# A change to a kernel

A Trainium2 kernel in raw Bass. Each change is traced through the code before it is run; then its result is given, and at the end why.

## The inputs

The reference program's inputs, by name, type and shape:

~~~text
x: float32 [8, 512, 256]
cond_1024: float32 [8, 256]
L0_cond_router_W: float32 [512, 8]
L0_cond_router_bias: float32 [8]
L0_cond_w1: float32 [256, 512]
L0_cond_w3: float32 [256, 512]
L0_cond_w2: float32 [512, 256]
L0_cond_W1e: float32 [8, 256, 256]
L0_cond_W2e: float32 [8, 256, 256]
L1_cond_Wxz: float32 [256, 256]
L1_cond_bxz: float32 [256]
L1_cond_Whz: float32 [256, 256]
L1_cond_bhz: float32 [256]
L1_cond_Wxr: float32 [256, 256]
L1_cond_bxr: float32 [256]
L1_cond_Whr: float32 [256, 256]
L1_cond_bhr: float32 [256]
L1_cond_Wxh: float32 [256, 256]
L1_cond_bxh: float32 [256]
L1_cond_Whh: float32 [256, 256]
L1_cond_bhh: float32 [256]
L1_cond_Whq: float32 [256, 256]
L1_cond_bhq: float32 [256]
~~~

## The kernel

This version passes the check below. Parts that the changes do not touch are left out, as marked.

~~~python
import concourse.bass as bass
from concourse import mybir
from contextlib import ExitStack
def moe_then_gru(nc, x, cond, router_w, router_b, w1, w3, w2, we1, we2,
                 wxz, bxz, whz, bhz, wxr, bxr, whr, bhr, wxh, bxh, whh, bhh, whq, bhq, out):
    F32 = mybir.dt.float32
    F32R = mybir.dt.float32r
    ALU = mybir.AluOpType
    ACT = mybir.ActivationFunctionType
    AX = mybir.AxisListType
    B, T, C = x.shape
    P = 128
    TS = P // B
    NT = T // TS
    KC = C // P
    HS = w1.shape[1]
    NE = we1.shape[0]
    HE = we1.shape[2]
    NSH = HS // P
    NUP = NSH + NE
    NDN = 1 + NE
    NG = 4
    GW = C // NG
    Q = 32
    NI = GW // Q
    GATES = 3
    RW = GATES * GW
    PAIR = 2 * P
    HRING = 3
    TOP_K = 2
    SHARE = 1.0 / (1 + TOP_K)
    HALF = TS // 2
    ctx = ExitStack()
    with ctx:
        def sb(name, shape, dtype=F32):
            return ctx.enter_context(nc.sbuf_tensor(name, shape, dtype))
        def sem(name):
            return ctx.enter_context(nc.semaphore(name))
        x_all = sb("x_all", [P, NT, C])
# ... lines 40 to 57 left out
        wqT = sb("wqT", [P, NI, C])
        bias_rows = sb("bias_rows", [P, NG, RW])
        bias_q = sb("bias_q", [P, C])
# ... lines 61 to 81 left out
        we1_raw = late_x.rearrange("p (e k h) -> p e k h", e=NE, k=KC)
        first_sig = x_all[:, NT // 2 - 4:NT // 2, :].rearrange("p n c -> p (n c)").rearrange("p (u t) -> p u t", u=NSH)
        late_xT = xT_all[:, NT // 2:, :, :].rearrange("p n k t -> p (n k t)")
        x_blocks = xT_all[:, 8:10, :, :]
        w1_raw, w3_raw = (late_xT[:, KC * HS * (2 + i):KC * HS * (3 + i)].rearrange("p (k h) -> p k h", k=KC) for i in range(2))
        bias_h = late_xT[:, 0:NG * RW].rearrange("p (j c) -> p j c", j=NG)
        spent = gru_raw[:, :, :, :].rearrange("p r o c -> p (r o c)")
        xs = spent[:, 0:TS * RW].rearrange("p (t c) -> p t c", t=TS)
        spent = spent[:, TS * RW:]
        later_sig = spent[:, 0:NSH * PAIR].rearrange("p (u t) -> p u t", u=NSH)
        spent = spent[:, NSH * PAIR:]
        xproj = spent[:, 0:NG * RW].rearrange("p (j c) -> p j c", j=NG)
        y_bias, y_out = (spent[:, NG * RW + i * C:NG * RW + (i + 1) * C] for i in range(2))
        yst = spent[:, NG * RW + 2 * C:NG * RW + 3 * C].rearrange("p (i t) -> p i t", i=NI)
        h0_rows = sb("h0_rows", [P, NI, Q])
        t_r = sb("t_r", [P, NI, Q])
        t_z = sb("t_z", [P, NI, Q])
        a_row = sb("a_row", [P, NI, Q])
        t_h = sb("t_h", [P, NI, Q])
        t_rT = sb("t_rT", [P, NI, Q])
        rhT = sb("rhT", [P, NI, B])
        h0T = sb("h0T", [P, NI, Q])
        factors = sb("factors", [P, NI, Q, 2])
        terms = sb("terms", [P, NI, Q, 2])
        hist = sb("hist", [P, TS, NI, B, 2])
        r_bank = ctx.enter_context(nc.psum_tensor("r_bank", [P, 512], F32))
        zc_bank = ctx.enter_context(nc.psum_tensor("zc_bank", [P, 512], F32))
        up_ps = [ctx.enter_context(nc.psum_tensor(f"up_ps{i}", [P, 512], F32)) for i in range(2)]
        dn_ps = [ctx.enter_context(nc.psum_tensor(f"dn_ps{i}", [P, 512], F32)) for i in range(2)]
        misc = ctx.enter_context(nc.psum_tensor("misc", [P, 512], F32))
        aux = ctx.enter_context(nc.psum_tensor("aux", [P, 512], F32))
        r_ps, z_ps, c_ps = r_bank[:, 0:GW], zc_bank[:, 0:GW], zc_bank[:, GW:2 * GW]
        tr_ps = [r_bank, zc_bank]
        by_group = nc.dram_tensor("gate_inputs_by_group", [NG, P, RW], F32, kind="Internal").ap()
# ... lines 116 to 147 left out
        x1T_done = sem("x1T_done")
# ... lines 149 to 164 left out
        hT_ready = sem("hT_ready")
# ... lines 166 to 170 left out
        th_ready = sem("th_ready")
        trT_done = sem("trT_done")
        a_ready = sem("a_ready")
        aT_done = sem("aT_done")
        thT_done = sem("thT_done")
        rhT_ready = sem("rhT_ready")
        yst_ready = sem("yst_ready")
        y_done = sem("y_done")
        kept_busy = sem("kept_busy")
        y_bias_done = sem("y_bias_done")
        y_ready = sem("y_ready")
        out_stored = sem("out_stored")
        EARLY = 4
        WEIGHTS = [(0, "x", 0), (2, "x", 1), (4, "x", 2), (1, "h", 0), (3, "h", 1), (5, "h", 2), (6, "q", 0)]
        WSCALE = {"x": [1.0, 1.0, 1.0], "h": [1.0, 1.0, 0.5], "q": [1.0]}
        HEAD_TR = [("x", 0), ("x", 1), ("cond", 0)]
        ROUND_TR = [[], [], [("w", 0), ("w", 1)], [("w", 2), ("w", 3)], [("w", 4), ("w", 5)], [("w", 6)], [], []]
        FEW = 2
        GROUPS = HEAD_TR + sum(ROUND_TR, [])
        NTR = len(GROUPS)
        WEIGHTS_DONE = GROUPS.index(("w", len(WEIGHTS) - 1)) + 1
# ... lines 192 to 194 left out
        LDR, LDG = 16 * 3, 16 * 7
        LDB = 16 * (2 * GATES + 1)
        COLS = [slice(i * GW, (i + 1) * GW) for i in range(GATES)]
        def in_round(e):
            sizes = [len(HEAD_TR)] + [len(r) for r in ROUND_TR]
            return range(sum(sizes[:e + 1]), sum(sizes[:e + 2]))
# ... lines 201 to 214 left out
        def sig(p):
            return first_sig if p == 0 else later_sig
        UNITS = [~0, ~1, ~2, ~3] + list(range(NE))
        NGR = 1 + NE
        UP_MM = 2 * KC * 3
        SPAN = 2 * TS
        FIRST_STEP = 6
        FIRST_R = SPAN - FIRST_STEP - TS
        NPAIR = NT // 2
        PIECES = 2
        PCOLS = GATES * C // PIECES
# ... lines 226 to 242 left out
        def chunks_of(g):
            return NSH if g == 0 else HE // P
        def in_slots(kind, i, tile, count):
            return [(kind, i, tile, part, 0, 2) for part in range(count)]
        HALVES = [(g, tile, k, h) for g in range(NGR - 1) for tile in range(2) for k in range(chunks_of(g)) for h in range(2)]
# ... lines 248 to 262 left out
        ADD2 = {0: [(NE, -2)], 6: [(NE, -1)], 14: [(0, 0)], 15: [(0, 1)], 17: [(1, 0)], 18: [(1, 1)], 19: [(2, 0)], 21: [(2, 1)], 23: [(3, 0)],
                24: [(3, 1)], 25: [(4, 0)], 26: [(4, 1)], 27: [(5, 0)], 28: [(5, 1)], 29: [(6, 0)], 30: [(6, 1)], 31: [(7, 0), (7, 1)]}
        UP_ACT2 = {3: 0, 6: 1, 8: 2, 10: 3, 13: 4, 15: 5, 18: 6, 20: 7, 23: 8, 25: 9, 27: 10, 31: 11}
        X1_EVEN2, X1_ODD2 = 1, 7
        SILU1 = {4: 0, 7: 1, 9: 2, 12: 3}
        HIDDEN2 = {4: 0, 7: 1, 9: 2, 12: 3}
        HEAD_UNITS = [u for r, u in SILU1.items() if r < FIRST_R]
        BIAS2 = {3: (0, -2), 5: (1, -2), 10: (0, -1), 11: (1, -1)}
        FINISH2 = {2: -4, 22: -3}
        RESIDUAL1 = {3: -4, 23: -3}
        X_HIGH2, X_LOW2 = 14, 16
        LATE_XT2 = {8: 0, 13: 1}
        LOGITS2 = {11: (0, 0), 12: (0, 1), 15: (1, 0), 17: (1, 1)}
        BASE1, TANH1 = 18, 19
        ROUTE_AHEAD1 = [r for r in range(20, SPAN) if r != 23]
        ROUTE1 = [0, 1, 2, 5, 6, 8, 10, 11, 13, 14, 15, 16, 17]
        LATE_LOADS = NG * 2 * KC + 1
        def place_xT(t):
            return t if t < EARLY else EARLY + t % 4
        def pair_xT(p):
            at = place_xT(2 * p)
            return xT_all[:, at:at + 2, :, :].rearrange("p n k t -> p (n k t)")
        def turn(t, g):
            return 2 * (NGR * (t // 2) + g) + t % 2
        def place_of(n, s):
            sp = s + TS * ((n + 1) % 2)
            return (n + 1) // 2 + (sp >= FIRST_STEP), (sp - FIRST_STEP) % SPAN
        def stages(n):
            return 0 <= n < NT, 0 <= n + 1 < NT, 0 <= n - 1 < NT
        def x1_bank(t):
            return misc if t % 2 == 0 else aux
        def iterations(body):
            for n in range(NT + 1):
                body(n, *stages(n))
        block = ctx.enter_context(nc.Block())
        @block.sync
        def _(sp):
            def load_x(i, tiles):
                for n in range(tiles.start, tiles.stop):
                    sp.dma_start(x_all[:, n, :], x[:, n * TS:(n + 1) * TS, :]).then_inc(ld_x[i], 16)
            def load_gru(r):
                sp.dma_start(raw[r][:, :, :], gru_w[r].rearrange("(o p) c -> p o c", p=P)).then_inc(ld_gru, 16)
            load_x(0, slice(0, 2))
            sp.dma_start(w1_raw, w1.rearrange("(k p) h -> p k h", p=P)).then_inc(ld_w13[0], 16)
            sp.dma_start(w3_raw, w3.rearrange("(k p) h -> p k h", p=P)).then_inc(ld_w13[1], 16)
# ... lines 308 to 321 left out
            for gate in range(GATES):
                for dst, src in ((bias_rows, gate_bx[gate]), (bias_h, gate_bh[gate])):
                    sp.dma_start(dst[:, :, COLS[gate]], src.rearrange("(a j n) -> a j n", a=1, j=NG)
                                 .to_broadcast([P, NG, GW])).then_inc(ld_bias, 16)
            sp.dma_start(bias_q[:, :], bhq.rearrange("(a c) -> a c", a=1).to_broadcast([P, C])).then_inc(ld_bias, 16)
            def load_late(t):
                for j in range(NG):
                    for b in range(2):
                        for k in range(KC):
                            src = x[b::2, t * TS:(t + 1) * TS, k * P + Q * j:k * P + Q * (j + 1)].rearrange("i t c -> t i c")
                            sp.dma_start(x_blocks[Q * j + TS * b:Q * j + TS * (b + 1), t % 2, k, :]
                                         .rearrange("t (i c) -> t i c", i=NG), src).then_inc(ld_late[t % 2], 16)
                sp.dma_start(x_all[:, t, :], x[:, t * TS:(t + 1) * TS, :]).then_inc(ld_late[t % 2], 16)
            load_late(EARLY)
            load_late(EARLY + 1)
            def store_inputs(t, q):
                groups = slice(q * NG // PIECES, (q + 1) * NG // PIECES)
                sp.wait_ge(xp_ready, PIECES * t + q + 1)
                sp.dma_start(by_group[groups, :, :].rearrange("j p c -> p j c"), xproj[:, groups, :]).then_inc(xp_stored[q], 16)
            def gate_rows(q, half, done):
                for j in range(q * NG // PIECES, (q + 1) * NG // PIECES):
                    src = by_group[j, :, :].rearrange("(b t) c -> b t c", b=B)[:, half * HALF:(half + 1) * HALF, :]
                    sp.dma_start(xs[Q * j:Q * j + B, half * HALF:(half + 1) * HALF, :], src).then_inc(done, 16)
            for q in range(PIECES):
                store_inputs(0, q)
            sp.wait_ge(xs_zeroed, 1)
            for q in range(PIECES):
                sp.wait_ge(xp_stored[q], 16)
                gate_rows(q, 0, xs_first)
            for q in range(PIECES):
                gate_rows(q, 1, xs_second)
            sp.wait_ge(shared_ready, NSH)
            sp.wait_ge(we1_split, NE)
            def store_out(t):
                sp.wait_ge(y_ready, t + 1)
                sp.dma_start(out[:, t * TS:(t + 1) * TS, :], y_out[:, :]).then_inc(out_stored, 16)
            def body(n, scan, proj, outs):
                if n % 2 == 0 and n > 0:
                    store_out(n - 2)
                if proj:
                    sp.wait_ge(xs_second, 16 * NG * (n + 1))
                    for q in range(PIECES):
                        store_inputs(n + 1, q)
                    sp.wait_ge(seeded_zc, TS * n + HALF)
                    for q in range(PIECES):
                        sp.wait_ge(xp_stored[q], 16 * (n + 2))
                        gate_rows(q, 0, xs_first)
                if n % 2 == 0 and n > 0:
                    store_out(n - 1)
                if proj:
                    sp.wait_ge(seeded_zc, TS * (n + 1))
                    for q in range(PIECES):
                        gate_rows(q, 1, xs_second)
                if n % 2 == 0 and n + EARLY + 2 < NT:
                    sp.wait_ge(late_xT_ready, n + 2)
                    load_late(n + EARLY + 2)
                    load_late(n + EARLY + 3)
            iterations(body)
            sp.wait_ge(out_stored, 16 * NT)
        @block.gpsimd
        def _(pool):
            pool.memset(h0_rows[:, :, :], 0.0).then_inc(ident0, 1)
            pool.memset(ident[:, :], 0.0).then_inc(ident0, 1)
            pool.wait_ge(ident0, 2)
            pool.affine_select(out=ident[:, :], in_=ident[:, :], compare_op=ALU.not_equal, fill=1.0, base=0,
                               pattern=[[-1, P]], channel_multiplier=1).then_inc(ident_ready, 1)
            for e in range(NE):
                pool.memset(rank[:, e:e + 1], float(NE - e)).then_inc(ident0, 1)
            pool.memset(zeros[:, :], 0.0).then_inc(ident0, 1)
            pool.memset(factors[:, :, :, :], 0.0).then_inc(ident0, 1)
            pool.wait_ge(ident0, 2 + NE + 2)
            pool.drain().then_inc(consts_ready, 1)
            pool.wait_ge(ld_gru, LDG)
            for r, w in ordered.items():
                for o in range(KC):
                    pool.tensor_copy(w[:, o, :].rearrange("p (i j c) -> p i j c", i=NI, j=NG),
                                     raw[r][:, o, :].rearrange("p (j i c) -> p i j c", j=NG, i=NI)).then_inc(ordered_done, 1)
            pool.wait_ge(tr_done, WEIGHTS_DONE)
            pool.memset(xs, 0.0).then_inc(xs_zeroed, 1)
        @block.scalar
        def _(act):
            def take(m):
                act.wait_ge(tr_done, m + 1)
                dst, src, s = evacuate(m)
                act.activation(dst, src, ACT.Copy, scale=s).then_inc(tr_act, 1)
            def take_round(e):
                for m in in_round(e):
                    if m % 2 == 0:
                        take(m)
            def score_tanh(i, tiles):
                act.wait_ge(logits_ready, i + 1)
                act.activation(score[:, tiles, :], logits[:, tiles, :], ACT.Tanh, scale=0.5).then_inc(score_ready, 1)
            def consume_up(p, place):
                u, ps = UNITS[place], up_ps[place % 2]
                act.wait_ge(up_done, len(UNITS) * p + place + 1)
                if u < 0:
                    act.activation(sig(p)[:, ~u, :], ps[:, 0:PAIR], ACT.Tanh, scale=0.5).then_inc(sig_done, 1)
                else:
                    if u >= HRING:
                        act.wait_ge(dn_done, turn(2 * p + 1, u - HRING + 1) + 1)
                    elif p > 0:
                        act.wait_ge(dn_done, turn(2 * p - 1, (u - NE) % HRING + NE - HRING + 1) + 1)
                    act.activation(hid_e[:, u % HRING, :, :].rearrange("p k t -> p (k t)"), ps[:, 0:2 * PAIR], ACT.Gelu)\
                       .then_inc(gelu_ready, 1)
            def split_x(p):
                if p > 1:
                    act.wait_ge(up_done, len(UNITS) * (p - 1))
                elif p == 0:
                    act.wait_ge(tr_act, 1)
                else:
                    act.wait_ge(tr_dve, 1)
                act.activation(x_high[:, p % 2, :, :, :].rearrange("p n k t -> p (n k t)"),
                               pair_xT(p), ACT.Copy).then_inc(x_high_ready, 1)
            def split_w13():
                for half in range(2):
                    cols = slice(half * HS // 2, (half + 1) * HS // 2)
                    for i, (raw_w, high) in enumerate(((w1_raw, w1_high), (w3_raw, w3_high))):
                        act.wait_ge(ld_w13[i], 16)
                        act.activation(high[:, :, cols], raw_w[:, :, cols], ACT.Copy).then_inc(w13_high_ready, 1)
            def split_we1(e):
                act.wait_ge(ld_we1[e >= FEW], 16)
                act.activation(we1_high[:, e, :, :], we1_raw[:, e, :, :], ACT.Copy).then_inc(we1_high_ready, 1)
            def seed_r(n, s):
                if (n, s) == (0, 0):
                    act.wait_ge(bits_set, 2)
                else:
                    act.wait_ge(tr_ready, NI * (TS * n + s))
                act.activation(r_ps, xs[:, s, 0:GW], ACT.Copy).then_inc(seeded_r, 1)
            def seed_zc(n, s):
                if (n, s) == (0, 0):
                    act.wait_ge(bits_set, 2)
                else:
                    act.wait_ge(th_ready, NI * (TS * n + s))
                act.activation(zc_bank[:, 0:2 * GW], xs[:, s, GW:RW], ACT.Copy).then_inc(seeded_zc, 1)
            def keep_states(t):
                act.wait_ge(hT_ready, NI * (TS * (t + 1) + 1))
                if t > 0:
                    act.wait_ge(y_done, t)
                act.activation(yst[:, :, :].rearrange("p i (b t) -> p i b t", b=B),
                               hist[:, :, :, :, 1].rearrange("p t i b -> p i b t"), ACT.Copy).then_inc(yst_ready, 1)
            def copy_x1T(t):
                act.wait_ge(x1T_done, t + 1)
                act.activation(x1T[:, t % 2, :, :].rearrange("p k t -> p (k t)"), x1_bank(t)[:, 0:C], ACT.Copy).then_inc(x1T_ready[1], 1)
            take(0)
            split_x(0)
            split_w13()
            consume_up(0, 0)
            consume_up(0, 1)
            take(2)
            split_we1(0)
# ... lines 472 to 483 left out
            for u in HEAD_UNITS:
                if u == 2:
                    copy_x1T(1)
                consume_up(1, u)
            act.wait_ge(xs_first, 16 * NG)
            seed_r(0, 0)
            seed_zc(0, 0)
            def body(n, scan, proj, outs):
                for s in range(TS):
                    p, r = place_of(n, s)
                    last = s + 1 == TS
                    after = (n, s + 1) if scan and not last else (n + 1, 0) if proj and last else None
                    if scan:
                        for i in range(NI):
                            if i == 0:
                                act.wait_ge(r_done, TS * n + s + 1)
                            act.activation(t_r[:, i, :], r_ps[:, i * Q:(i + 1) * Q], ACT.Tanh, scale=0.5).then_inc(tr_ready, 1)
                        act.wait_ge(z_done, TS * n + s + 1)
                        act.activation(t_z[:, :, :].rearrange("p i q -> p (i q)"), z_ps, ACT.Tanh, scale=0.5).then_inc(tz_ready, 1)
                    if after:
                        if s + 1 == HALF:
                            act.wait_ge(xs_second, 16 * NG * (n + 1))
                        if last:
                            act.wait_ge(xs_first, 16 * NG * (n + 2))
                        seed_r(*after)
                    if scan:
                        act.wait_ge(tz_ready, TS * n + s + 1)
                        act.activation(a_row[:, :, :], t_z[:, :, :], ACT.Copy, bias=0.5, scale=-0.5).then_inc(a_ready, 1)
                    if outs and s == 0:
                        keep_states(n - 1)
                    if EARLY <= 2 * p + 2 < NT and r == TANH1:
                        score_tanh(p, slice(2 * p + 2, 2 * p + 4))
                    if scan:
                        for i in range(NI):
                            if i == 0:
                                act.wait_ge(c_done, TS * n + s + 1)
                            act.activation(t_h[:, i, :], c_ps[:, i * Q:(i + 1) * Q], ACT.Tanh, scale=-1.0).then_inc(th_ready, 1)
                    if after:
                        seed_zc(*after)
                    if 0 <= p < NPAIR and r in UP_ACT2:
                        consume_up(p, UP_ACT2[r])
                    if 0 < p + 1 < NPAIR and r == X_HIGH2:
                        split_x(p + 1)
                    if 0 < p <= NPAIR and r == X1_ODD2:
                        copy_x1T(2 * p - 1)
            iterations(body)
        @block.vector
        def _(dve):
            chain = [0]
            def link(ins):
                chain[0] += 1
                ins.then_inc(dve_setup, 1)
                dve.wait_ge(dve_setup, chain[0])
            def over_tiles(a, tiles):
                return a.rearrange("p (a e) -> p a e", a=1).to_broadcast([P, tiles.stop - tiles.start, NE])
            def over_experts(a):
                return a.rearrange("p (n a) -> p n a", a=1).to_broadcast([P, a.shape[-1], NE])
            def take(m):
                dve.wait_ge(tr_done, m + 1)
                dst, src, s = evacuate(m)
                dve.tensor_scalar(dst, src, s, None, ALU.mult).then_inc(tr_dve, 1)
            def take_round(e):
                for m in in_round(e):
                    if m % 2 == 1:
                        take(m)
            def add_base(i, tiles):
                dve.wait_ge(logits_done, i + 1)
                dve.tensor_tensor(logits[:, tiles, :], misc[:, 0:(tiles.stop - tiles.start) * NE].rearrange("p (n e) -> p n e", e=NE),
                                  over_tiles(rbase[:, :], tiles), ALU.add).then_inc(logits_ready, 1)
            def score_tiles(tiles):
                dve.wait_ge(consts_ready, 1)
                dve.wait_ge(score_ready, max(tiles.start // 2, 1))
                link(dve.tensor_scalar(score[:, tiles, :], score[:, tiles, :], 0.5, 0.5, ALU.mult, ALU.add))
            def select(tiles):
                link(dve.tensor_tensor(sel[:, tiles, :], score[:, tiles, :], over_tiles(rbias[:, :], tiles), ALU.add))
            def find_best(tiles, first):
                return [lambda: link(dve.tensor_reduce(best[:, tiles], sel[:, tiles, :], AX.X, ALU.max)),
                        lambda: link(dve.tensor_tensor(hit[:, tiles, :], sel[:, tiles, :], over_experts(best[:, tiles]), ALU.is_equal)),
                        lambda: link(dve.tensor_tensor(hit[:, tiles, :], hit[:, tiles, :], over_tiles(rank[:, :], tiles), ALU.mult)),
                        lambda: link(dve.tensor_reduce(best[:, tiles], hit[:, tiles, :], AX.X, ALU.max)),
                        lambda: link(dve.tensor_tensor(first[:, tiles, :], hit[:, tiles, :], over_experts(best[:, tiles]), ALU.is_equal))]
            def route(tiles):
                def no_first():
                    link(dve.scalar_tensor_tensor(sel[:, tiles, :], mask[:, tiles, :], -1e30, sel[:, tiles, :], ALU.mult, ALU.add))
                def shares():
                    link(dve.scalar_tensor_tensor(rden[:, tiles], rden[:, tiles], SHARE, okay[:, tiles], ALU.mult, ALU.mult))
                def gates():
                    dve.tensor_tensor(gates_all[:, tiles, :], score[:, tiles, :], mask[:, tiles, :], ALU.add).then_inc(gates_ready, 1)
                return [lambda: score_tiles(tiles), lambda: select(tiles), *find_best(tiles, mask), no_first,
                        *find_best(tiles, first),
# ... lines 574 to 582 left out
            def gate_biases():
                dve.wait_ge(ld_bias, LDB)
                for gate in range(GATES):
                    dve.tensor_tensor(bias_rows[:, :, COLS[gate]], bias_rows[:, :, COLS[gate]], bias_h[:, :, COLS[gate]], ALU.add).then_inc(bias_ready, 1)
            def shared_silu(p, u):
                dve.wait_ge(sig_done, NSH * p + u + 1)
                dve.scalar_tensor_tensor(sig(p)[:, u, :], sig(p)[:, u, :], 1.0, up_ps[u % 2][:, 0:PAIR], ALU.add, ALU.mult)\
                   .then_inc(silu_done, 1)
            def shared_hidden(p, u):
                dve.wait_ge(silu_done, NSH * p + u + 1)
                dve.tensor_tensor(hid[:, u, :], sig(p)[:, u, :], up_ps[u % 2][:, PAIR:2 * PAIR], ALU.mult).then_inc(shared_ready, 1)
            def split_x(p):
                dve.wait_ge(x_high_ready, p + 1)
                if p > 1:
                    dve.wait_ge(up_done, len(UNITS) * (p - 1))
                dve.tensor_tensor(x_low[:, p % 2, :, :, :].rearrange("p n k t -> p (n k t)"),
                                  pair_xT(p),
                                  x_high[:, p % 2, :, :, :].rearrange("p n k t -> p (n k t)").bitcast(F32), ALU.subtract)\
                   .then_inc(x_split, 1)
            def split_w13():
                for half in range(2):
                    cols = slice(half * HS // 2, (half + 1) * HS // 2)
                    for i, (low, raw_w, high) in enumerate(((w1_low, w1_raw, w1_high), (w3_low, w3_raw, w3_high))):
                        dve.wait_ge(w13_high_ready, 2 * half + i + 1)
                        dve.tensor_tensor(low[:, :, cols], raw_w[:, :, cols], high[:, :, cols].bitcast(F32), ALU.subtract).then_inc(w13_split, 1)
            def split_we1(e):
                dve.wait_ge(we1_high_ready, e + 1)
                dve.tensor_tensor(we1_low[:, e, :, :], we1_raw[:, e, :, :], we1_high[:, e, :, :].bitcast(F32), ALU.subtract)\
                   .then_inc(we1_split, 1)
            def accumulate(t, g):
                dve.wait_ge(dn_done, turn(t, g) + 1)
                if g > 0:
                    dve.wait_ge(acc_done, turn(t, g - 1) + 1)
                if g == 1 and t % 2 == 0:
                    dve.wait_ge(gates_ready, max(t // 2, 1))
                dve.scalar_tensor_tensor(x_all[:, t, :], dn_ps[t % 2][:, 0:C],
                                         0.5 * SHARE if g == 0 else gates_all[:, t, g - 1:g],
                                         x_all[:, t, :], ALU.mult, ALU.add).then_inc(acc_done, 1)
            def add_bias(t, q):
                dve.wait_ge(xp_done, PIECES * t + q + 1)
                if t > 0:
                    dve.wait_ge(xp_stored[q], 16 * t)
                elif q == 0:
                    dve.wait_ge(bias_ready, GATES)
                cols = slice(q * PCOLS, (q + 1) * PCOLS)
                dve.tensor_tensor(xproj[:, :, :].rearrange("p j c -> p (j c)")[:, cols], dn_ps[q][:, 0:PCOLS],
                                  bias_rows[:, :, :].rearrange("p j c -> p (j c)")[:, cols], ALU.add).then_inc(xp_ready, 1)
            def copy_x1T(t):
                dve.wait_ge(x1T_done, t + 1)
                dve.tensor_copy(x1T[:, t % 2, :, :].rearrange("p k t -> p (k t)"), x1_bank(t)[:, 0:C]).then_inc(x1T_ready[0], 1)
            def finish_out(t):
                dve.wait_ge(y_done, t + 1)
                if t > 0:
                    dve.wait_ge(y_ready, t)
                dve.tensor_tensor(y_bias[:, :], aux[:, 0:C], bias_q[:, :], ALU.add).then_inc(y_bias_done, 1)
            def add_x1(t):
                dve.wait_ge(y_bias_done, t + 1)
                if t > 0:
                    dve.wait_ge(out_stored, 16 * t)
                dve.tensor_tensor(y_out[:, :], y_bias[:, :], x_all[:, t, :], ALU.add).then_inc(y_ready, 1)
            def shared(p, u):
                shared_silu(p, u)
                shared_hidden(p, u)
            def late_xT(t):
                dve.wait_ge(ld_late[t % 2], 16 * LATE_LOADS * ((t - EARLY) // 2 + 1))
                dve.transpose(xT_all[:, place_xT(t), :, :].rearrange("p k t -> p (k t)"),
                              x_blocks[:, t % 2, :, :].rearrange("p k t -> p (k t)")).then_inc(late_xT_ready, 1)
            split_x(0)
            split_w13()
# ... lines 652 to 670 left out
            for e in range(2, NE):
# ... lines 672 to 678 left out
                if e == 5:
                    dve.wait_ge(ld_h0, 16 * NG)
                    link(dve.transpose(h0T[:, :, :].rearrange("p i q -> p (i q)"), h0_rows[:, :, :].rearrange("p i q -> p (i q)")))
                    for i in range(NI):
                        dve.tensor_copy(hist[:, TS - 1, i, :, 1], h0T[:, i, 0:B]).then_inc(hT_ready, 1)
                if e == NE - 2:
                    split_x(1)
# ... lines 686 to 696 left out
            def late_routing(p, r):
                if r == BASE1 and EARLY <= 2 * p + 2 < NT:
                    add_base(p, slice(2 * p + 2, 2 * p + 4))
                if r in ROUTE_AHEAD1:
                    first_tile, at = 2 * p + 2, ROUTE_AHEAD1.index(r)
                elif r in ROUTE1:
                    first_tile, at = 2 * p, len(ROUTE_AHEAD1) + ROUTE1.index(r)
                else:
                    return
                if EARLY <= first_tile < NT:
                    ops = route(slice(first_tile, first_tile + 2))
                    assert len(ops) == len(ROUTE_AHEAD1) + len(ROUTE1)
                    ops[at]()
            def body(n, scan, proj, outs):
                for s in range(TS):
                    old = hist[:, (s - 1) % TS, :, :, 1]
                    g = NI * (TS * n + s)
                    p, r = place_of(n, s)
                    if scan:
                        for i in range(NI):
                            dve.wait_ge(tr_ready, g + i + 1)
                            dve.transpose(t_rT[:, i, :], t_r[:, i, :]).then_inc(trT_done, 1)
                        for i in range(NI):
                            dve.wait_ge(trT_done, g + i + 1)
                            dve.scalar_tensor_tensor(rhT[:, i, :], t_rT[:, i, 0:B], 1.0, old[:, i, :], ALU.add, ALU.mult)\
                               .then_inc(rhT_ready, 1)
                        dve.wait_ge(a_ready, TS * n + s + 1)
                        dve.transpose(factors[:, :, :, 1].rearrange("p i q -> p (i q)"), a_row[:, :, :].rearrange("p i q -> p (i q)"))\
                           .then_inc(aT_done, 1)
                    if 0 <= p < NPAIR and r in SILU1:
                        shared_silu(p, SILU1[r])
                    if r in RESIDUAL1 and 0 <= 2 * p + RESIDUAL1[r] < NT:
                        add_x1(2 * p + RESIDUAL1[r])
                    late_routing(p, r)
                    if scan:
                        dve.wait_ge(aT_done, TS * n + s + 1)
                        dve.scalar_tensor_tensor(terms[:, :, 0:B, 1], factors[:, :, 0:B, 1], 1.0, old, ALU.subtract, ALU.mult)
                        for i in range(NI):
                            dve.wait_ge(th_ready, g + i + 1)
                            dve.transpose(terms[:, i, :, 0], t_h[:, i, :]).then_inc(thT_done, 1)
                        for i in range(NI):
                            dve.wait_ge(thT_done, g + i + 1)
                            dve.tensor_tensor_scan(hist[:, s, i, :, :].rearrange("p b e -> p (b e)"),
                                                   factors[:, i, 0:B, :].rearrange("p b e -> p (b e)"),
                                                   terms[:, i, 0:B, :].rearrange("p b e -> p (b e)"),
                                                   0.0, ALU.mult, ALU.subtract).then_inc(hT_ready, 1)
                    if 0 <= p < NPAIR and r in HIDDEN2:
                        shared_hidden(p, HIDDEN2[r])
                    for group, tile in ADD2.get(r, ()):
                        if 0 <= 2 * p + tile < NT:
                            accumulate(2 * p + tile, group)
                    if r in BIAS2 and 0 <= 2 * p + BIAS2[r][1] < NT:
                        add_bias(2 * p + BIAS2[r][1], BIAS2[r][0])
                    if 0 < p <= NPAIR and r == X1_EVEN2:
                        copy_x1T(2 * p - 2)
                    if r in FINISH2 and 0 <= 2 * p + FINISH2[r] < NT:
                        finish_out(2 * p + FINISH2[r])
                    if r in LATE_XT2 and EARLY < 2 * p + 2 + LATE_XT2[r] < NT:
                        late_xT(2 * p + 2 + LATE_XT2[r])
                    if 0 < p + 1 < NPAIR and r == X_LOW2:
                        split_x(p + 1)
            iterations(body)
        @block.tensor
        def _(pe):
            pe.wait_ge(ident_ready, 1)
            pe.wait_ge(consts_ready, 1)
            def warm(count):
                for _ in range(count):
                    pe.matmul(aux[:, 0:P], zeros[:, :], zeros[:, :], start=True, stop=True).then_inc(warmed, 1)
            def transposes(m):
                kind, i = GROUPS[m]
                if m >= 2:
                    pe.wait_ge(tr_act if m % 2 == 0 else tr_dve, m // 2)
                if kind == "x":
                    pe.wait_ge(ld_x[i], 16 * 2)
                    blocks = [x_all[:, 2 * i + n, k * P:(k + 1) * P] for n in range(2) for k in range(KC)]
# ... lines 773 to 786 left out
            def early_logits():
                pe.wait_ge(tr_act, 2)
                pe.wait_ge(tr_dve, 1)
                for k in range(KC):
                    product(misc, NT * NE, NE, condT[:, k, :], rw_sb[:, KC + k, :], k == 0, k == KC - 1)
                for i in range(EARLY):
                    for k in range(KC):
                        last = product(misc, i * NE, NE, xT_all[:, i, k, :], rw_sb[:, k, :], k == 0, k == KC - 1)
                last.then_inc(logits_done, 1)
            def set_bits():
                pe.wait_ge(tr_act, (NTR + 1) // 2)
                pe.wait_ge(tr_dve, NTR // 2)
                for ps in (r_bank, zc_bank):
                    pe.matmul(ps[:, 0:2 * GW], zeros[:, :], zeros[:, 0:2 * GW], start=True, stop=True).then_inc(bits_set, 1)
            def product(ps, col, cols, lhsT, rhs, first, last):
                for j in reversed(range(NG)):
                    done = pe.matmul(ps[Q * j:Q * (j + 1), col:col + cols], lhsT[:, Q * j:Q * (j + 1)], rhs,
                                     start=first, stop=last, tile_position=(0, Q * j), skip_group_check=True)
                return done
            def up(p, m):
# ... lines 807 to 829 left out
                if m % UP_MM == UP_MM - 1:
                    done.then_inc(up_done, 1)
            def full_product(ps, cols, lhsT, rhs, first, last):
                return pe.matmul(ps[:, 0:cols], lhsT, rhs, start=first, stop=last, skip_group_check=True)
            def down(t, g, k, begin=0, end=2, full=False):
                cols = slice((t % 2) * P, (t % 2 + 1) * P)
                if k == 0 and begin == 0:
                    if g == 0 and t > 1:
                        pe.wait_ge(xp_ready, PIECES * (t - 1) + 1 - t % 2)
                    if g == NE and t % 2 == 1:
                        pe.wait_ge(xp_ready, PIECES * t)
                    if g > 0 or t > 1:
                        pe.wait_ge(acc_done, turn(t, g - 1) + 1)
                    if t == 0 and g == 0:
                        pe.wait_ge(ld_w2, 16)
                    if t == 0 and g in (1, FEW + 1):
                        pe.wait_ge(ld_we2[g > FEW], 16)
                    if g > 0 and t % 2 == 0:
                        pe.wait_ge(gelu_ready, NE * (t // 2) + g)
                if g == 0:
                    if t % 2 == 0 and begin == 0:
                        pe.wait_ge(shared_ready, NSH * (t // 2) + k + 1)
                    lhsT, w = hid[:, k, cols], w2_sb[:, k, :]
                else:
                    lhsT, w = hid_e[:, (g - 1) % HRING, k, cols], we2_sb[:, g - 1, k, :]
                if full:
                    done = full_product(dn_ps[t % 2], C, lhsT, w, k == 0, k == chunks_of(g) - 1)
                else:
                    done = product(dn_ps[t % 2], begin * P, (end - begin) * P, lhsT, w[:, begin * P:end * P],
                                   k == 0 and begin == 0, k == chunks_of(g) - 1)
                if k == chunks_of(g) - 1 and end == 2:
                    done.then_inc(dn_done, 1)
            def transpose_x1(t):
                pe.wait_ge(acc_done, turn(t, NGR - 1) + 1)
                if t < 2:
                    pe.wait_ge(logits_ready, 1)
                if t >= EARLY - 2 and t % 2 == 0 and t + 2 < NT:
                    pe.wait_ge(logits_ready, t // 2 + 1)
                if t % 2 == 1 and t > 1:
                    pe.wait_ge(y_bias_done, t - 2)
                for k in range(KC):
                    done = pe.transpose(x1_bank(t)[:, k * P:(k + 1) * P], x_all[:, t, k * P:(k + 1) * P], ident[:, :])
                done.then_inc(x1T_done, 1)
            def project(t, q, k, full=False):
                if k == 0:
                    if t % 2 == 1:
                        pe.wait_ge(xp_ready, PIECES * (t - 1) + q + 1)
                    if q == 0:
                        pe.wait_ge(x1T_ready[t % 2], t // 2 + 1)
                rhs = wxT[:, k, :, :].rearrange("p j c -> p (j c)")[:, q * PCOLS:(q + 1) * PCOLS]
                if full:
                    done = full_product(dn_ps[q], PCOLS, x1T[:, t % 2, k, :], rhs, k == 0, k == KC - 1)
                else:
                    done = product(dn_ps[q], 0, PCOLS, x1T[:, t % 2, k, :], rhs, k == 0, k == KC - 1)
                if k == KC - 1:
                    done.then_inc(xp_done, 1)
            def tile_logits(t, k):
                if k == 0:
                    pe.wait_ge(late_xT_ready, t - EARLY + 1)
                done = product(misc, t % 2 * NE, NE, xT_all[:, place_xT(t), k, :], rw_sb[:, k, :], k == 0, k == KC - 1)
                if t % 2 == 1 and k == KC - 1:
                    done.then_inc(logits_done, 1)
            def output(t, i):
                if i == 0:
                    pe.wait_ge(yst_ready, t + 1)
                    if t % 2 == 1 and t + 2 < NT:
                        pe.wait_ge(x1T_ready[1], (t + 3) // 2)
                    elif t > 0:
                        pe.wait_ge(y_bias_done, t)
                done = product(aux, 0, C, yst[:, i, :], wqT[:, i, :], i == 0, i == NI - 1)
                if i == NI - 1:
                    done.then_inc(y_done, 1)
            def fill_up(p, r, scan):
                if r in PROJ1 and 0 <= 2 * p + PROJ1[r][0] < NT:
                    tile, q, k = PROJ1[r]
                    project(2 * p + tile, q, k)
                elif 0 <= p < NPAIR:
                    for m in GAP1[r]:
                        up(p, m)
                    for _, g, tile, k, begin, end in DOWNS1[r]:
                        down(2 * p + tile, g, k, begin, end)
                elif scan and p >= NPAIR:
                    keep_busy()
            def fill_rest(p, r, scan):
                if r in X1_2 and 0 <= 2 * p + X1_2[r] < NT:
                    transpose_x1(2 * p + X1_2[r])
                if 0 <= p < NPAIR:
                    for m in UP_GAP2[r]:
                        up(p, m)
                for kind, g, tile, part, begin, end in GAP2[r]:
                    t = 2 * p + tile
                    if kind == "down" and 0 <= t < NT:
                        down(t, g, part, begin, end)
                    elif kind == "out" and 0 <= t < NT:
                        output(t, part)
                if scan and p >= NPAIR and r not in LAST_DOWN2 and r not in OUT2:
                    keep_busy()
                if r in LOGITS2 and EARLY <= 2 * p + 2 + LOGITS2[r][0] < NT:
                    tile_logits(2 * p + 2 + LOGITS2[r][0], LOGITS2[r][1])
            def gate_product(ps, gate, lhsT, k):
                for j in reversed(range(NG)):
                    done = pe.matmul(ps[Q * j:Q * j + B, :], lhsT[:, k, :], whT[:, gate, k, j * GW:(j + 1) * GW], start=False,
                                     stop=(k == NI - 1), tile_position=(0, Q * j), skip_group_check=True)
                return done
            def keep_busy():
                pe.wait_ge(gelu_ready, NE * NPAIR - 1)
                product(up_ps[0], 0, PAIR, zeros, w2_sb[:, 0, 0:PAIR], True, True).then_inc(kept_busy, 1)
            def unit(p, place):
                for m in range(UP_MM * place, UP_MM * (place + 1)):
                    up(p, m)
            def whole_down(t, g):
                for k in range(chunks_of(g)):
                    down(t, g, k, full=True)
# ... lines 943 to 980 left out
            for r in range(FIRST_R):
                if r in PROJ1 and PROJ1[r][0] == -1:
                    project(1, *PROJ1[r][1:], full=True)
            def body(n, scan, proj, outs):
                for s in range(TS):
                    hT = hist[:, (s - 1) % TS, :, :, 1]
                    g = NI * (TS * n + s)
                    p, r = place_of(n, s)
                    if scan:
                        if (n, s) == (0, 0):
                            pe.wait_ge(seeded_r, 1)
                        for k in range(NI):
                            pe.wait_ge(hT_ready, g + k + 1)
                            done = gate_product(r_ps, 0, hT, k)
                        done.then_inc(r_done, 1)
                        pe.wait_ge(seeded_zc, TS * n + s + 1)
                        for k in range(NI):
                            done = gate_product(z_ps, 1, hT, k)
                        done.then_inc(z_done, 1)
                    fill_up(p, r, scan)
                    if scan:
                        for k in range(NI):
                            pe.wait_ge(rhT_ready, g + k + 1)
                            if k == 0:
                                pe.wait_ge(tz_ready, TS * n + s + 1)
                            done = gate_product(c_ps, 2, rhT, k)
                        done.then_inc(c_done, 1)
                    fill_rest(p, r, scan)
            iterations(body)
_INS = ['x', 'cond_1024', 'L0_cond_router_W', 'L0_cond_router_bias', 'L0_cond_w1', 'L0_cond_w3', 'L0_cond_w2',
        'L0_cond_W1e', 'L0_cond_W2e', 'L1_cond_Wxz', 'L1_cond_bxz', 'L1_cond_Whz', 'L1_cond_bhz', 'L1_cond_Wxr',
        'L1_cond_bxr', 'L1_cond_Whr', 'L1_cond_bhr', 'L1_cond_Wxh', 'L1_cond_bxh', 'L1_cond_Whh', 'L1_cond_bhh',
        'L1_cond_Whq', 'L1_cond_bhq']
def kernel(**inputs):
    import numpy as np
    import concourse.bacc as bacc
    from concourse.bass_utils import run_bass_kernel_spmd
    nc = bacc.Bacc("TRN2", target_bir_lowering=False, num_devices=1)
    arrays, args = {}, []
    for name in _INS:
        a = np.ascontiguousarray(inputs[name])
        arrays[f"in_{name}"] = a
        args.append(nc.dram_tensor(f"in_{name}", a.shape, mybir.dt.from_np(a.dtype), kind="ExternalInput").ap())
    args.append(nc.dram_tensor("out_0", arrays["in_x"].shape, mybir.dt.float32, kind="ExternalOutput").ap())
# ... lines 1025 to 1028 left out
~~~

## The check

Each version is built for the chip and then run in the instruction-level simulator with its race detector on. The run must end, and the outputs must be finite and agree with the reference within bounds. A version can fail by a data race, a semaphore race, a deadlock, NaN or inf, wrong values, a read of memory that it has not written, or a refusal by the build. The simulator fills memory that was never written with NaN and refuses most reads of bytes that still belong to an earlier tile.

## Change 1, to the kernel above

~~~diff
--- before.py
+++ after.py
@@ -91,8 +91,9 @@
         later_sig = spent[:, 0:NSH * PAIR].rearrange("p (u t) -> p u t", u=NSH)
         spent = spent[:, NSH * PAIR:]
         xproj = spent[:, 0:NG * RW].rearrange("p (j c) -> p j c", j=NG)
-        y_bias, y_out = (spent[:, NG * RW + i * C:NG * RW + (i + 1) * C] for i in range(2))
+        y_out = spent[:, NG * RW + C:NG * RW + 2 * C]
         yst = spent[:, NG * RW + 2 * C:NG * RW + 3 * C].rearrange("p (i t) -> p i t", i=NI)
+        yst_by_sequence = yst.rearrange("p i (b t) -> p i b t", b=B)
         h0_rows = sb("h0_rows", [P, NI, Q])
         t_r = sb("t_r", [P, NI, Q])
         t_z = sb("t_z", [P, NI, Q])
@@ -177,7 +178,8 @@
         yst_ready = sem("yst_ready")
         y_done = sem("y_done")
         kept_busy = sem("kept_busy")
-        y_bias_done = sem("y_bias_done")
+        x1_biased = sem("x1_biased")
+        last_kept = sem("last_kept")
         y_ready = sem("y_ready")
         out_stored = sem("out_stored")
         EARLY = 4
@@ -269,7 +271,7 @@
         HEAD_UNITS = [u for r, u in SILU1.items() if r < FIRST_R]
         BIAS2 = {3: (0, -2), 5: (1, -2), 10: (0, -1), 11: (1, -1)}
         FINISH2 = {2: -4, 22: -3}
-        RESIDUAL1 = {3: -4, 23: -3}
+        BIASED1 = {3: -3, 23: -2}
         X_HIGH2, X_LOW2 = 14, 16
         LATE_XT2 = {8: 0, 13: 1}
         LOGITS2 = {11: (0, 0), 12: (0, 1), 15: (1, 0), 17: (1, 1)}
@@ -291,6 +293,8 @@
             return 0 <= n < NT, 0 <= n + 1 < NT, 0 <= n - 1 < NT
         def x1_bank(t):
             return misc if t % 2 == 0 else aux
+        def last_bank(h):
+            return misc if h else aux
         def iterations(body):
             for n in range(NT + 1):
                 body(n, *stages(n))
@@ -355,6 +359,11 @@
             def store_out(t):
                 sp.wait_ge(y_ready, t + 1)
                 sp.dma_start(out[:, t * TS:(t + 1) * TS, :], y_out[:, :]).then_inc(out_stored, 16)
+            def store_last():
+                for h in range(2):
+                    cols = slice(h * P, (h + 1) * P)
+                    sp.wait_ge(y_ready, NT + h)
+                    sp.dma_start(out[:, (NT - 1) * TS:NT * TS, cols], y_out[:, cols]).then_inc(out_stored, 16)
             def body(n, scan, proj, outs):
                 if n % 2 == 0 and n > 0:
                     store_out(n - 2)
@@ -366,7 +375,7 @@
                     for q in range(PIECES):
                         sp.wait_ge(xp_stored[q], 16 * (n + 2))
                         gate_rows(q, 0, xs_first)
-                if n % 2 == 0 and n > 0:
+                if n % 2 == 0 and 0 < n < NT:
                     store_out(n - 1)
                 if proj:
                     sp.wait_ge(seeded_zc, TS * (n + 1))
@@ -377,7 +386,8 @@
                     load_late(n + EARLY + 2)
                     load_late(n + EARLY + 3)
             iterations(body)
-            sp.wait_ge(out_stored, 16 * NT)
+            store_last()
+            sp.wait_ge(out_stored, 16 * (NT + 1))
         @block.gpsimd
         def _(pool):
             pool.memset(h0_rows[:, :, :], 0.0).then_inc(ident0, 1)
@@ -459,6 +469,11 @@
                     act.wait_ge(y_done, t)
                 act.activation(yst[:, :, :].rearrange("p i (b t) -> p i b t", b=B),
                                hist[:, :, :, :, 1].rearrange("p t i b -> p i b t"), ACT.Copy).then_inc(yst_ready, 1)
+            def keep_all_but_last():
+                act.wait_ge(hT_ready, NI * TS * NT)
+                act.wait_ge(y_done, NT - 1)
+                act.activation(yst_by_sequence[:, :, :, 0:TS - 1],
+                               hist[:, 0:TS - 1, :, :, 1].rearrange("p t i b -> p i b t"), ACT.Copy).then_inc(yst_ready, 1)
             def copy_x1T(t):
                 act.wait_ge(x1T_done, t + 1)
                 act.activation(x1T[:, t % 2, :, :].rearrange("p k t -> p (k t)"), x1_bank(t)[:, 0:C], ACT.Copy).then_inc(x1T_ready[1], 1)
@@ -509,7 +524,7 @@
                     if scan:
                         act.wait_ge(tz_ready, TS * n + s + 1)
                         act.activation(a_row[:, :, :], t_z[:, :, :], ACT.Copy, bias=0.5, scale=-0.5).then_inc(a_ready, 1)
-                    if outs and s == 0:
+                    if outs and n < NT and s == 0:
                         keep_states(n - 1)
                     if EARLY <= 2 * p + 2 < NT and r == TANH1:
                         score_tanh(p, slice(2 * p + 2, 2 * p + 4))
@@ -518,6 +533,8 @@
                             if i == 0:
                                 act.wait_ge(c_done, TS * n + s + 1)
                             act.activation(t_h[:, i, :], c_ps[:, i * Q:(i + 1) * Q], ACT.Tanh, scale=-1.0).then_inc(th_ready, 1)
+                    if (n, s) == (NT - 1, TS - 1):
+                        keep_all_but_last()
                     if after:
                         seed_zc(*after)
                     if 0 <= p < NPAIR and r in UP_ACT2:
@@ -630,16 +647,25 @@
             def copy_x1T(t):
                 dve.wait_ge(x1T_done, t + 1)
                 dve.tensor_copy(x1T[:, t % 2, :, :].rearrange("p k t -> p (k t)"), x1_bank(t)[:, 0:C]).then_inc(x1T_ready[0], 1)
+            def add_output_bias(t):
+                dve.wait_ge(x1T_done, t + 1)
+                dve.tensor_tensor(x_all[:, t, :], x_all[:, t, :], bias_q[:, :], ALU.add).then_inc(x1_biased, 1)
             def finish_out(t):
                 dve.wait_ge(y_done, t + 1)
-                if t > 0:
-                    dve.wait_ge(y_ready, t)
-                dve.tensor_tensor(y_bias[:, :], aux[:, 0:C], bias_q[:, :], ALU.add).then_inc(y_bias_done, 1)
-            def add_x1(t):
-                dve.wait_ge(y_bias_done, t + 1)
+                dve.wait_ge(x1_biased, t + 1)
                 if t > 0:
                     dve.wait_ge(out_stored, 16 * t)
-                dve.tensor_tensor(y_out[:, :], y_bias[:, :], x_all[:, t, :], ALU.add).then_inc(y_ready, 1)
+                dve.tensor_tensor(y_out[:, :], aux[:, 0:C], x_all[:, t, :], ALU.add).then_inc(y_ready, 1)
+            def finish_last():
+                for i in range(NI):
+                    dve.wait_ge(hT_ready, NI * TS * NT + i + 1)
+                    dve.tensor_copy(yst_by_sequence[:, i, :, TS - 1], hist[:, TS - 1, i, :, 1]).then_inc(last_kept, 1)
+                dve.wait_ge(x1_biased, NT)
+                dve.wait_ge(out_stored, 16 * (NT - 1))
+                for h in range(2):
+                    cols = slice(h * P, (h + 1) * P)
+                    dve.wait_ge(y_done, NT + h)
+                    dve.tensor_tensor(y_out[:, cols], last_bank(h)[:, 0:P], x_all[:, NT - 1, cols], ALU.add).then_inc(y_ready, 1)
             def shared(p, u):
                 shared_silu(p, u)
                 shared_hidden(p, u)
@@ -725,8 +751,8 @@
                            .then_inc(aT_done, 1)
                     if 0 <= p < NPAIR and r in SILU1:
                         shared_silu(p, SILU1[r])
-                    if r in RESIDUAL1 and 0 <= 2 * p + RESIDUAL1[r] < NT:
-                        add_x1(2 * p + RESIDUAL1[r])
+                    if r in BIASED1 and 0 <= 2 * p + BIASED1[r] < NT:
+                        add_output_bias(2 * p + BIASED1[r])
                     late_routing(p, r)
                     if scan:
                         dve.wait_ge(aT_done, TS * n + s + 1)
@@ -749,13 +775,14 @@
                         add_bias(2 * p + BIAS2[r][1], BIAS2[r][0])
                     if 0 < p <= NPAIR and r == X1_EVEN2:
                         copy_x1T(2 * p - 2)
-                    if r in FINISH2 and 0 <= 2 * p + FINISH2[r] < NT:
+                    if r in FINISH2 and 0 <= 2 * p + FINISH2[r] < NT - 1:
                         finish_out(2 * p + FINISH2[r])
                     if r in LATE_XT2 and EARLY < 2 * p + 2 + LATE_XT2[r] < NT:
                         late_xT(2 * p + 2 + LATE_XT2[r])
                     if 0 < p + 1 < NPAIR and r == X_LOW2:
                         split_x(p + 1)
             iterations(body)
+            finish_last()
         @block.tensor
         def _(pe):
             pe.wait_ge(ident_ready, 1)
@@ -866,7 +893,7 @@
                 if t >= EARLY - 2 and t % 2 == 0 and t + 2 < NT:
                     pe.wait_ge(logits_ready, t // 2 + 1)
                 if t % 2 == 1 and t > 1:
-                    pe.wait_ge(y_bias_done, t - 2)
+                    pe.wait_ge(y_ready, t - 2)
                 for k in range(KC):
                     done = pe.transpose(x1_bank(t)[:, k * P:(k + 1) * P], x_all[:, t, k * P:(k + 1) * P], ident[:, :])
                 done.then_inc(x1T_done, 1)
@@ -895,9 +922,17 @@
                     if t % 2 == 1 and t + 2 < NT:
                         pe.wait_ge(x1T_ready[1], (t + 3) // 2)
                     elif t > 0:
-                        pe.wait_ge(y_bias_done, t)
+                        pe.wait_ge(y_ready, t)
                 done = product(aux, 0, C, yst[:, i, :], wqT[:, i, :], i == 0, i == NI - 1)
                 if i == NI - 1:
+                    done.then_inc(y_done, 1)
+            def last_output():
+                pe.wait_ge(y_ready, NT - 1)
+                pe.wait_ge(yst_ready, NT)
+                for h in range(2):
+                    for i in range(NI):
+                        pe.wait_ge(last_kept, i + 1)
+                        done = product(last_bank(h), 0, P, yst[:, i, :], wqT[:, i, h * P:(h + 1) * P], i == 0, i == NI - 1)
                     done.then_inc(y_done, 1)
             def fill_up(p, r, scan):
                 if r in PROJ1 and 0 <= 2 * p + PROJ1[r][0] < NT:
@@ -920,7 +955,7 @@
                     t = 2 * p + tile
                     if kind == "down" and 0 <= t < NT:
                         down(t, g, part, begin, end)
-                    elif kind == "out" and 0 <= t < NT:
+                    elif kind == "out" and 0 <= t < NT - 1:
                         output(t, part)
                 if scan and p >= NPAIR and r not in LAST_DOWN2 and r not in OUT2:
                     keep_busy()
@@ -1007,6 +1042,7 @@
                         done.then_inc(c_done, 1)
                     fill_rest(p, r, scan)
             iterations(body)
+            last_output()
 _INS = ['x', 'cond_1024', 'L0_cond_router_W', 'L0_cond_router_bias', 'L0_cond_w1', 'L0_cond_w3', 'L0_cond_w2',
         'L0_cond_W1e', 'L0_cond_W2e', 'L1_cond_Wxz', 'L1_cond_bxz', 'L1_cond_Whz', 'L1_cond_bhz', 'L1_cond_Wxr',
         'L1_cond_bxr', 'L1_cond_Whr', 'L1_cond_bhr', 'L1_cond_Wxh', 'L1_cond_bxh', 'L1_cond_Whh', 'L1_cond_bhh',
~~~

### Trace

**Step 1. Hunks in order.**
- Views: `y_bias` goes. `y_out` becomes `spent[NG*RW+C : NG*RW+2C]`. `yst_by_sequence` is a 4-D view of `yst`.
- Semaphores: `y_bias_done` goes, `x1_biased` and `last_kept` come.
- `RESIDUAL1` becomes `BIASED1 = {3: -3, 23: -2}`; `last_bank(h)` is aux or misc.
- SP: `store_last`, the second store guarded by `n < NT`, final wait `16 * (NT + 1)`.
- ACT: `keep_all_but_last`; `keep_states` only for `n < NT`.
- DVE: `add_output_bias` writes x_all; `finish_out` writes y_out directly; `finish_last`.
- PE: waits move from `y_bias_done` to `y_ready`; `output` only for `t < NT - 1`; `last_output` uses aux and misc.

**Step 2. Sizes.** The tables run to r = 31, so SPAN = 32, TS = 16, B = 8. The two P-wide halves need C = 256, which agrees with 2C floats of `hid_e` output per up bank; then KC = 2, GW = 64, NI = 2. NT is even, since NPAIR = NT//2. The new `y_out` offset equals the old i = 1 slice, so nothing moves.

**Step 3. Where the rounds fall.** From `place_of`: for even n, p = n/2+1 and r = s+10. For odd n, s < 6 gives p = (n+1)/2, r = s+26, and s ≥ 6 gives p = (n+3)/2, r = s-6.
- `BIASED1`: r = 3 is odd n, s = 9, t = n+3-3 = n. r = 23 is even n, s = 13, t = n. So t = 0 is biased at n = 0 and t = NT-1 at n = NT-1. At n = NT the index is NT and the guard skips it. Every tile gets exactly one bias, in order.
- `FINISH2`: r = 2 is odd n, s = 8, t = n-1; r = 22 is even n, s = 12, t = n-1. Tile t is finished one iteration after its bias. Tile NT-1 would come at n = NT and is excluded by `< NT - 1`.

**Step 4. Does the bias reach x1 before its transpose reads it, or before accumulation ends?** `add_output_bias` has `dve.wait_ge(x1T_done, t + 1)`. The transpose increments that after `pe.wait_ge(acc_done, turn(t, NGR - 1) + 1)`. Both the last accumulation and the PE read are behind it. `copy_x1T` for even t comes at n = t-1 and for odd t at n = t-2, so this wait is already met at n = t. `bias_q` arrived under `LDB`, which `gate_biases` waits for in full. `load_late` fills tiles n+6 and n+7, never tile n. The later read has `dve.wait_ge(x1_biased, t + 1)`, which closes the same-engine read-after-write that the Trainium skill's VectorE page warns about.

**Step 5. aux between outputs and odd x1 transposes.** Odd t > 1 waits `y_ready >= t - 2`, meaning `finish_out(t-3)` has read aux. In the new code that read is the instruction that increments `y_ready`. `output(t)` waits either `y_ready >= t`, or the ACT copy of tile t+2, whose transpose waited `y_ready >= t`. The protection is as tight as before.

**Step 6. Can the new `out_stored` wait in `finish_out` form a cycle?** PE now depends on it through `y_ready`. At odd n, s = 8, DVE needs `out_stored >= 16(n-1)`, so store n-2. SP issues it in body m = n-1 as `store_out(m-1)`, after `seeded_zc >= TS*m + HALF` and after the first-half gate rows; it needs `y_ready >= m`, given at (m, s = 12). The inputs of tile m+1 that SP stores earlier in this body come from `add_bias` at even m, s = 0 and 1. All precede n. At even n, s = 12, store n-2 is the first thing in SP's body n and needs `y_ready >= n-1`, given at n-1, s = 8. The `xs_first` rows ACT wants at the end of m are issued before `store_out(m-1)`; its `xs_second` rows are not wanted until step 7 of m+1. No cycle. For n = 1 and t = 0 there is no store wait.

**Step 7. Keeping the last states.** The initial state gives NI increments of `hT_ready`; through step 14 of tile NT-1 it reaches 2 + 2(16NT-1) = 32NT = `NI * TS * NT`. The ACT wait therefore covers slots 0..14 and not slot 15. It sits after the th activations of step 15 and depends only on step 14, so DVE's last step is not held back. `y_done >= NT-1` protects yst from `output(NT-2)`, whose finish is at n = NT-1, s = 8. Shapes are [128, 2, 8, 15] on both sides, three free dimensions. DVE at that moment writes hist slot 15, outside the read.

**Step 8. yst column 15.** DVE waits 32NT+1 and 32NT+2, the last two counts. It has already waited `y_done >= NT-1` in `finish_out(NT-2)`, so the old PE reads and, behind them, ACT's earlier whole-yst write are ordered. ACT's 0..14 write may overlap in time with DVE's column 15. Is that a race? The bytes are disjoint though interleaved with stride 16. The kernel already has interleaved cross-engine access: ACT writes the second column half of `w1_high` in every k block while DVE may read the first half, and that passes. The overlap holds no shared byte.

**Step 9. `last_output`.** `y_ready >= NT-1` means aux was read for NT-2. For misc, its last DVE reader is `copy_x1T(NT-2)`, at n = NT-3, earlier on the strict-FIFO DVE queue than that increment, and the projection waited for it too. `yst_ready` reaches NT-1 from `keep_states` (n = 1..NT-1) plus one, so NT. `last_kept >= i+1` covers each i. Each half starts with `i == 0` and ends at i = 1 in its own bank, so the second start clears no bits of the first. PE writing misc while DVE reads aux touches different banks. The matmul operands remain fp32 SBUF slices of widths 32 and 128.

**Step 10. Final counts.** `y_done`: NT-1, then NT and NT+1, matching `NT + h`. `y_ready`: the same, matching SP. `out_stored`: (NT-1) full stores and two halves give 16(NT+1). `finish_last` waits `16 * (NT - 1)` before overwriting y_out, and `store_out(NT-2)` runs in SP's body NT before `store_last`. Skipping `store_out(NT-1)` there avoids a double store. The half DMAs name disjoint columns of y_out and out, each with 8×16×128 elements.

**Step 11. Leftovers.** With n = NT, p = NPAIR+1, so no accumulate, bias or copy remains. No printed line still uses `y_bias` or `y_bias_done`. Parts of the PE head and the gap tables are left out; nothing there is assumed, save that finishing NT-2 at s = 8 already required its output before then.

**Step 12. Weighing.** No count, bank or lifetime disagrees. The riskiest new access is PE's read of yst, written by two engines; `pe.wait_ge(yst_ready, NT)` with `pe.wait_ge(last_kept, i + 1)` closes it. The forecast is a pass, with small residual doubt over the interleaved writes and the unseen lines.

Verdict before the run: it passes the check (chance of passing: 88 in 100).

### Result

The version passed the check. It also gave the right result on a Trainium2 chip.

## Why change 1 passed

A near version failed with a data race:

~~~text
PsumBankConflict: PSUM bank conflict (core 0): DVE READ(aux) and the earlier PE WRITE(aux) both use PSUM bank 7, partitions 0-31, and nothing orders them: the earlier instruction is PE instruction #19120 and engine DVE is only synchronized with PE instructions through #19112.
Prior Instruction I-45119 :  PE Matmult out=[dt.float32@aux_set+128:[[512, 32], [1, 128]]] in=[dt.float32@wqT_set+384:[[512, 128], [1, 128]], dt.float32@gru_raw_set+5504:[[5632, 128], [1, 32]]] start_tensor_calc=False stop_tensor_calc=True tile_size=(128, 32) tile_position=(0, 0)  update:S[y_done]++1
[cut]
~~~

From that version to this one:

~~~diff
--- before.py
+++ after.py
@@ -294,4 +294,6 @@
         def x1_bank(t):
             return misc if t % 2 == 0 else aux
+        def last_bank(h):
+            return misc if h else aux
         def iterations(body):
             for n in range(NT + 1):
@@ -664,5 +666,5 @@
                     cols = slice(h * P, (h + 1) * P)
                     dve.wait_ge(y_done, NT + h)
-                    dve.tensor_tensor(y_out[:, cols], aux[:, cols], x_all[:, NT - 1, cols], ALU.add).then_inc(y_ready, 1)
+                    dve.tensor_tensor(y_out[:, cols], last_bank(h)[:, 0:P], x_all[:, NT - 1, cols], ALU.add).then_inc(y_ready, 1)
             def shared(p, u):
                 shared_silu(p, u)
@@ -931,5 +933,5 @@
                     for i in range(NI):
                         pe.wait_ge(last_kept, i + 1)
-                        done = product(aux, h * P, P, yst[:, i, :], wqT[:, i, h * P:(h + 1) * P], h == 0 and i == 0, i == NI - 1)
+                        done = product(last_bank(h), 0, P, yst[:, i, :], wqT[:, i, h * P:(h + 1) * P], i == 0, i == NI - 1)
                     done.then_inc(y_done, 1)
             def fill_up(p, r, scan):
~~~

The easiest place to break is the overlap that `finish_last` creates. `dve.wait_ge(y_done, NT + h)` lets DVE read half 0 while PE still multiplies half 1. `last_bank(h)` puts half 0 in aux and half 1 in misc, so the two never share a bank.

The near version kept both halves in aux. Columns were disjoint, but the checker compares banks. Its message names the PE matmul with output `aux_set+128` and weights `wqT_set+384`: h = 1, i = 1, partitions 0-31, the last one, which raises `y_done`. DVE was synchronized only through #19112. The gap to #19120 is 8, which equals the NI × NG = 2 × 4 matmuls of half 1, so #19112 is likely the last matmul of half 0, and the DVE access likely the h = 0 read, since the h = 1 read waits for `NT + 1`.

The deciding rule is in the message and in the Trainium skill's PSUM page: engines must be kept apart by bank and quadrant, not by address. Reuse of aux is closed by `pe.wait_ge(y_ready, NT - 1)`. That increment follows `copy_x1T(NT-2)`, misc's last earlier reader, on the in-order DVE queue.

The trace in hindsight. The forecast was right. Step 9 decided it: "PE writing misc while DVE reads aux touches different banks" names exactly what the near version lacked. Recounted: 32NT before the last step, `y_done` and `y_ready` ending at NT+1, `out_stored` at 16(NT+1), tile t biased at n = t and, for t < NT-1, finished at n = t+1. The reason in step 2 for an even NT is weak: `NPAIR = NT // 2` is a floor division and does not prove it. The pairwise handling of tiles, as in `load_late(n + EARLY + 2)` with `load_late(n + EARLY + 3)`, is the better sign. Step 11 rightly set the left-out gap tables aside; nothing else rested on them. The pass settles its doubt for this build, and the doubt of step 8 over ACT and DVE writing interleaved columns of yst, which the checker accepted. Step 12 ranked yst as the riskiest access; the near run shows the bank split mattered at least as much.

To carry over. When a last PSUM result is split so that one engine reads the first part while TensorE writes the second, check that the parts lie in different banks (or quadrants). Disjoint columns of one bank, with a wait that covers only the first part, are not enough.
